# A change to a kernel

A Trainium2 kernel in raw Bass. Each change is traced through the code before it is run; then its result is given, and at the end why.

## The inputs

From the reference program:

~~~python
kernel_name = 'mk_gnn_preln_d4_gnn_r8_c5aa60'
~~~

The reference program's inputs, by name, type and shape:

~~~text
x: float32 [6250, 48]
src: int32 [206250]
dst: int32 [206250]
edge_attr_40: float32 [206250, 40]
edge_type_4: int32 [206250]
edge_type_8: int32 [206250]
edge_weight: float32 [206250]
edge_weight1: float32 [206250, 1]
node_type_119: int32 [6250]
node_vec: float32 [6250]
L0_gnn_W1: float32 [48, 40]
L0_gnn_b1: float32 [48]
L0_gnn_W2: float32 [48, 48]
L0_gnn_b2: float32 [48]
L0_gnn_emb: float32 [119, 32]
L0_gnn_adaptW: float32 [32, 32]
L0_gnn_gamma: float32 [48]
L0_gnn_beta: float32 [48]
L1_gnn_W: float32 [192, 48]
L1_gnn_b: float32 [48]
L2_gnn_weight1: float32 [8, 48, 48]
L2_gnn_weight2: float32 [8, 48, 48]
L2_gnn_bias1: float32 [48]
L2_gnn_bias2: float32 [48]
~~~

## The kernel

This version passes the check below. Parts that the changes do not touch are left out, as marked.

~~~python
import concourse.bass as bass
from concourse import mybir
from contextlib import ExitStack
import numpy as np
fp32 = mybir.dt.float32
bf16 = mybir.dt.bfloat16
i32 = mybir.dt.int32
ALU = mybir.AluOpType
ACT = mybir.ActivationFunctionType
AX = mybir.AxisListType
P = 128
N = 6250
H = 48
E = 206250
R = 40
G = 32
NTYPE = 119
NREL1, NREL2 = 4, 8
NT = -(-N // P)
NP = NT * P
T = 16
CH = T * P
NC = -(-E // CH)
EP = NC * CH
NE = NC * T
ITEMS = NC + NT - 1
# ... lines 27 to 35 left out
def allocate(nc, ctx):
    m = Memory()
    def sb(name, shape, dt=fp32):
        return ctx.enter_context(nc.sbuf_tensor(name, shape, dt))
# ... lines 40 to 49 left out
    m.acc = sb("acc", [P, NT, H + 2])
    m.emb = sb("emb_rows", [P, NT, 2 * G])
    m.mult = sb("mult", [P, NT])
    m.rdeg = sb("rdeg", [P, NT])
    m.iota = sb("iota", [P, P])
    m.node = sb("node", [P, NT])
# ... lines 56 to 59 left out
    m.sfirst = sb("sfirst", [1, NC], i32)
    m.slast = sb("slast", [1, NC], i32)
    m.dfirst = sb("dfirst", [1, NC], i32)
    m.dlast = sb("dlast", [1, NC], i32)
    m.stat = sb("stat", [P, 4, NT])
    m.square = sb("square", [P, H])
    m.zero = sb("zero_bf", [P, 512], bf16)
# ... lines 67 to 75 left out
    m.sp_turns, m.pool_turns, m.pe_turns, m.dve_turns = (
        ctx.enter_context(nc.semaphore(n)) for n in ("sp_turns", "pool_turns", "pe_turns", "dve_turns"))
# ... lines 78 to 92 left out
def over_steps(eng, total, ring, step):
# ... lines 94 to 96 left out
    with eng.Fori(1, rounds) as v:
        u = eng.snap(v, min_val=1, max_val=rounds - 1)
# ... lines 99 to 102 left out
def over_chunks(eng, chunk, ring=2):
    over_steps(eng, NC, ring, chunk)
def before(n, least):
    return isinstance(n, int) and n < least
def col(n):
    return bass.ds(n, 1) if not isinstance(n, int) else slice(n, n + 1)
def over_items(eng, k, first, last, c, item):
    at = bass.ds(c, 1) if not isinstance(c, int) else slice(c, c + 1)
    lo = eng.value_load(first[0:1, at], min_val=0, max_val=NT - 1)
    hi = eng.value_load(last[0:1, at], min_val=0, max_val=NT - 1)
    with eng.Fori(lo, hi + 1) as v:
        item(eng.snap(k, min_val=0, max_val=NC + NT), eng.snap(v, min_val=0, max_val=NT - 1))
        eng.reg_add(k, k, 1)
    return hi
def cols(c, n=T):
    return bass.ds(c * n, n) if not isinstance(c, int) else slice(c * n, (c + 1) * n)
class Chain:
    def __init__(self, eng, sem, base=0):
        self.eng, self.sem, self.base, self.n = eng, sem, base, 0
# ... lines 122 to 125 left out
def layer_norm(nc, dve, link, m, src, out, scratch, var_ready, std_ready, nth, gamma=None, beta=None):
# ... lines 127 to 129 left out
    link(nc.vector.tensor_scalar(mean, mean, -1.0 / H, None, ALU.mult))
    link(nc.vector.tensor_tensor(out, src, wide(mean), ALU.add))
    link(nc.vector.tensor_tensor(scratch, out, out, ALU.mult))
    link(nc.vector.reduce_sum(var, scratch, AX.X))
    nc.vector.tensor_scalar(var, var, 1.0 / H, EPS, ALU.mult, ALU.add).then_inc(var_ready, 1)
    dve.wait_ge(std_ready, nth)
    link(nc.vector.reciprocal(var, m.stat[:, 2, :]))
    link(nc.vector.tensor_tensor(out, out, wide(var), ALU.mult))
    if gamma is None:
        link(nc.vector.tensor_scalar(out, out, 0.0, None, ALU.max))
    else:
        feat = lambda a: a.unsqueeze(1).to_broadcast([P, NT, H])
        link(nc.vector.tensor_tensor(out, out, feat(gamma), ALU.mult))
        link(nc.vector.tensor_tensor(out, out, feat(beta), ALU.add))
def split(nc, link, hi, mid, lo, x, rest):
    link(nc.vector.tensor_copy(hi, x))
    link(nc.vector.tensor_tensor(rest, x, hi, ALU.subtract))
# ... lines 147 to 151 left out
def sort_buffers(nc, ctx, m, name):
# ... lines 153 to 163 left out
    sem = lambda n: ctx.enter_context(nc.semaphore(name + n))
    b.counted, b.summed, b.prod_ready, b.added = sem("counted"), sem("summed"), sem("prod_ready"), sem("added")
    return b
def sort_places(nc, dve, link, b, raw, bucket_raw, out):
# ... lines 168 to 170 left out
    for t in range(NT):
        link(nc.vector.tensor_scalar(b.mask, b.bucket, float(t), 0.0, ALU.is_equal, ALU.add,
                                     accum_out=b.count[:, t:t + 1]))
    nc.vector.engine_nop().then_inc(b.counted, 1)
    dve.wait_ge(b.summed, 1)
    link(nc.vector.tensor_copy(b.offset[:, :], b.before_ps[:, :]))
    link(nc.vector.tensor_tensor_scan(b.end[:, :], b.one[:, 0:NT], b.total_ps[:, :], 0.0, ALU.mult, ALU.add))
    link(nc.vector.tensor_tensor(b.offset[:, 1:NT], b.offset[:, 1:NT], b.end[:, 0:NT - 1], ALU.add))
    for t in range(NT):
        link(nc.vector.tensor_scalar(b.mask, b.bucket, float(t), None, ALU.is_equal))
        link(nc.vector.tensor_tensor_scan(b.scan, b.one, b.mask, b.offset[:, t:t + 1], ALU.mult, ALU.add))
        if t >= 2:
            dve.wait_ge(b.added, t)
        nc.vector.tensor_tensor(b.prod[t % 2], b.scan, b.mask, ALU.mult).then_inc(b.prod_ready, 1)
# ... lines 185 to 187 left out
def sort_adds(nc, pool, b):
    nc.gpsimd.memset(b.place, -1.0).then_inc(b.added, 1)
    for t in range(NT):
        pool.wait_ge(b.prod_ready, t + 1)
        pool.wait_ge(b.added, t + 1)
        nc.gpsimd.tensor_tensor(b.place, b.place, b.prod[t % 2], ALU.add).then_inc(b.added, 1)
# ... lines 194 to 199 left out
def load(nc, ctx, m, ins, dram):
    raw_src, raw_dst = raw_views(m)
    _, after, tile_a, tile_b, diff = carve(m, [NE], [NE], [NE], [NE], [NE])
    after = after.bitcast(i32)
# ... lines 204 to 207 left out
    sem = lambda n: ctx.enter_context(nc.semaphore(n))
    dst_in, rest_in, iotas, dchain, worst_ready, worst_row = (
        sem("dst_in"), sem("rest_in"), sem("iotas"), sem("load_chain"), sem("worst_ready"), sem("worst_row"))
    with nc.Block() as block:
# ... lines 212 to 220 left out
        def _(pool):
            nc.gpsimd.iota(icol[:, :], [[1, P]], 0, 0)
            nc.gpsimd.iota(inode[:, :], [[P, NT]], 0, 1)
            nc.gpsimd.iota(ibase[:, :], [[P, NT]], 0, 0).then_inc(iotas, 1)
        @block.vector
        def _(dve):
            link = Chain(dve, dchain)
            dve.wait_ge(iotas, 1)
            nc.vector.tensor_copy(m.iota[:, :], icol[:, :])
            nc.vector.tensor_copy(m.iota_bf[:, :], icol[:, :])
            nc.vector.tensor_copy(m.base[:, :], ibase[:, :])
            nc.vector.memset(m.zero[:, :], 0.0)
            nc.vector.memset(m.ones[:, :], 1.0)
            link(nc.vector.tensor_copy(m.node[:, :], inode[:, :]))
            number = m.node[:, 0:1]
            nc.vector.tensor_scalar(m.lower[:, :], m.iota[:, :], number, None, ALU.is_gt)
            nc.vector.tensor_scalar(m.ident_bf[:, :], m.iota_bf[:, :], number, None, ALU.is_equal)
            link(nc.vector.tensor_scalar(m.ident[:, :], m.iota[:, :], number, None, ALU.is_equal))
# ... lines 239 to 250 left out
def reorder(nc, ctx, m, ins, dram):
# ... lines 252 to 254 left out
    spot_all = m.acc[:, :, :].rearrange("p j f -> p (j f)")[:, 0:NE].bitcast(i32)
    spot = ctx.enter_context(nc.sbuf_tensor("spot", [P, T], i32))
    b = sort_buffers(nc, ctx, m, "r_")
    sem = lambda n: ctx.enter_context(nc.semaphore(n))
    dchain, attr_in, filled, scattered, fields_in, dst_out, placed = (
        sem("r_chain"), sem("r_attr"), sem("r_filled"), sem("r_scattered"), sem("r_fields"), sem("r_dst"), sem("r_placed"))
    buffer_free = sem("r_free")
    def flag(eng):
        return eng.value_load(m.unsorted[0:1, 0:1], min_val=0, max_val=1)
    with nc.Block() as block:
        @block.sync
        def _(sp):
            with sp.If(flag(sp)), nc.allow_non_contiguous_dma(reason="the general path"):
                sp.wait_ge(placed, 1)
                with sp.Fori(0, NC) as v:
                    c = sp.snap(v, min_val=0, max_val=NC - 1)
                    sp.wait_ge(buffer_free, c + 1)
                    sp.sem_inc(m.sp_turns, 1)
                    sp.dma_start(edge[:, :, 0:R], ins.attr.rearrange("(c p t) r -> p c t r", p=P, t=T)[:, col(c), :, :]
                                 .rearrange("p c t r -> p (c t) r")).then_inc(attr_in, 16)
                sp.wait_ge(buffer_free, NC + 1)
                with sp.Fori(0, NC) as v:
                    c = sp.snap(v, min_val=0, max_val=NC - 1)
# ... lines 278 to 282 left out
                sp.wait_ge(fields_in, 16 * NC * len(fields))
# ... lines 284 to 292 left out
        def _(dve):
            with dve.If(flag(dve)):
                link = Chain(dve, dchain)
                sort_places(nc, dve, link, b, raw_dst, spot_all, spot_all)
                nc.vector.engine_nop().then_inc(placed, 1)
                with dve.Fori(0, NC) as v:
                    c = dve.snap(v, min_val=0, max_val=NC - 1)
# ... lines 300 to 305 left out
        def _(pool):
            with pool.If(flag(pool)):
                sort_adds(nc, pool, b)
                pool.sem_inc(buffer_free, 1)
                with pool.Fori(0, NC) as v:
                    c = pool.snap(v, min_val=0, max_val=NC - 1)
                    pool.wait_ge(filled, c + 1)
                    pool.sem_inc(m.pool_turns, 1)
                    for t in range(T):
                        nc.gpsimd.indirect_dma_start(
                            out=dram.sorted, out_offset=bass.IndirectOffsetOnAxis(ap=spot[:, t:t + 1], axis=0),
                            in_=edge[:, t, :], in_offset=None).then_inc(scattered, 16)
                    pool.wait_ge(scattered, c * (16 * T) + 16 * T)
                    pool.sem_inc(buffer_free, 1)
def setup(nc, ctx, m, ins, dram):
# ... lines 321 to 325 left out
    edge0, tiles = sb("edge0", [1, NC]), sb("tiles", [1, NC])
    iitem, item, item_chunk = sb("iitem", [1, ITEMS], i32), sb("item", [1, ITEMS]), sb("item_chunk", [1, ITEMS])
    iedge = sb("iedge", [1, NC], i32)
    draw = sb("draw", [1, 2, NC], i32)
# ... lines 330 to 333 left out
    sem = lambda n: ctx.enter_context(nc.semaphore(n))
# ... lines 335 to 337 left out
    var_ready, std_ready, dchain, cut_ready, angle, item_ready, base_ready = (
        sem("var0"), sem("std0"), sem("setup_chain"), sem("cut_ready"), sem("angle"), sem("item_ready"), sem("base_ready"))
    wide48 = lambda a: a.unsqueeze(2).to_broadcast([P, NT, H])
    with nc.Block() as block:
        @block.sync
        def _(sp):
            with nc.allow_non_contiguous_dma(reason="small arrays, once"):
# ... lines 345 to 349 left out
                sp.dma_start(m.mult[:, :], ins.mult).then_inc(x_in, 16)
# ... lines 351 to 355 left out
        def _(pool):
            nc.gpsimd.iota(iedge[:, :], [[CH, NC]], 0, 0)
            nc.gpsimd.iota(iitem[:, :], [[1, ITEMS]], 0, 0).then_inc(iotas, 1)
# ... lines 359 to 361 left out
            for j in range(NT):
                nc.gpsimd.indirect_dma_start(
                    out=m.emb[:, j, :], out_offset=None, in_=dram.emb,
                    in_offset=bass.IndirectOffsetOnAxis(ap=ztype[:, j:j + 1], axis=0)).then_inc(emb_rows_in, 16)
        @block.tensor
        def _(pe):
# ... lines 368 to 371 left out
            nc.tensor.matmul(ps_base[:, :], m.ones[0:1, :], item[:, :], start=True, stop=True).then_inc(base_ready, 1)
# ... lines 373 to 378 left out
        def _(dve):
            link = Chain(dve, dchain)
# ... lines 381 to 384 left out
            link(nc.vector.scalar_tensor_tensor(m.row1[:, :], m.dstf[:, :], float(NREL1), m.row1[:, :], ALU.mult, ALU.add))
            link(nc.vector.scalar_tensor_tensor(m.row2[:, :], m.srcf[:, :], float(NREL2), m.row2[:, :], ALU.mult, ALU.add))
# ... lines 387 to 390 left out
            link(nc.vector.scalar_tensor_tensor(angles, m.w[:, :], -1.0, m.w[:, :], ALU.mult, ALU.max))
            link(nc.vector.tensor_scalar(angles, angles, CUTOFF, None, ALU.min))
            nc.vector.tensor_scalar(m.cut[:, :], angles, -float(np.pi) / CUTOFF, HALFPI,
                                    ALU.mult, ALU.add).then_inc(angle, 1)
            link(nc.vector.tensor_scalar(inside, m.w[:, :], CUTOFF, 0.5, ALU.is_lt, ALU.mult))
            dve.wait_ge(cut_ready, 1)
            link(nc.vector.scalar_tensor_tensor(m.cut[:, :], m.cut[:, :], 1.0, inside, ALU.add, ALU.mult))
            dve.wait_ge(iotas, 1)
            nc.vector.tensor_copy(item[:, :], iitem[:, :])
            link(nc.vector.tensor_copy(edge0[:, :], iedge[:, :]))
            grid = m.work[0:1, 0:NC * NT].rearrange("p (c b) -> p c b", b=NT)
            tile_end = b.end[0:1, :].unsqueeze(1).to_broadcast([1, NC, NT])
            for out in (m.sfirst, m.slast):
                if out is m.slast:
                    link(nc.vector.tensor_scalar(edge0[:, :], edge0[:, :], float(CH - 1), None, ALU.add))
                link(nc.vector.tensor_tensor(grid, tile_end, edge0[0:1, :].unsqueeze(2).to_broadcast([1, NC, NT]),
# ... lines 407 to 409 left out
            link(nc.vector.tensor_tensor(tiles[:, :], tiles[:, :], item[:, 0:NC], ALU.add))
            grid = m.work[0:1, 0:(ITEMS * NC + 1) // 2 * 1].bitcast(bf16)[:, 0:ITEMS * NC].rearrange("p (k c) -> p k c", c=NC)
            link(nc.vector.tensor_tensor(grid, tiles[0:1, :].unsqueeze(1).to_broadcast([1, ITEMS, NC]),
                                         item[0:1, :].unsqueeze(2).to_broadcast([1, ITEMS, NC]), ALU.is_lt))
            link(nc.vector.reduce_sum(item_chunk[:, :], grid, AX.X))
            link(nc.vector.tensor_copy(m.ichunk[:, :], item_chunk[:, :]))
            link(nc.vector.tensor_tensor(item[:, :], item[:, :], item_chunk[:, :], ALU.subtract))
            nc.vector.tensor_copy(m.itile[:, :], item[:, :]).then_inc(item_ready, 1)
            dve.wait_ge(base_ready, 1)
            link(nc.vector.tensor_scalar(m.ibase[:, :], ps_base[:, :], float(P), None, ALU.mult))
# ... lines 420 to 423 left out
            link(nc.vector.tensor_tensor(rows[:, :, 0:H], m.h[:, :, :], wide48(m.mult[:, :]), ALU.mult))
            dve.wait_ge(emb_rows_in, 16 * NT)
            link(nc.vector.tensor_copy(rows[:, :, H:H + G], m.emb[:, :, G:2 * G]))
            link(nc.vector.tensor_copy(rows[:, :, H + G], m.mult[:, :]))
# ... lines 428 to 432 left out
def layer0_edges(nc, ctx, m, ins, dram):
    attr, dr0, dr1, onehot, z, rec0, rec1 = carve(
        m, [4, 512], [CH], [CH], [CH // 2], [2, 512], [T, REC], [T, REC])
    onehot = onehot.bitcast(bf16)
# ... lines 437 to 441 left out
    pb = lambda n, s: ctx.enter_context(nc.psum_tensor(n, s, fp32))
# ... lines 443 to 445 left out
    sem = lambda n: ctx.enter_context(nc.semaphore(n))
# ... lines 447 to 450 left out
    onehot_ready, onehot_free, chunk_items = sem("onehot_ready"), sem("onehot_free"), sem("chunk_items")
# ... lines 452 to 455 left out
    with nc.Block() as block:
        @block.sync
        def _(sp):
# ... lines 459 to 463 left out
            def loads(dst_row, attributes):
                def chunk(c, u, s):
                    if not before(c, 2):
                        sp.wait_ge(chunk_items, c - 1)
                        sp.sem_inc(m.sp_turns, 1)
                    sp.dma_start(drow[s], dst_row.rearrange("(c e) -> c e", e=CH)[col(c), :]
                                 .to_broadcast([P, CH])).then_inc(drow_in[s], 16)
                    for g in range(4):
                        if not before(c, 1):
                            sp.wait_ge(z_ready, c * 4 + (g - 3))
                            sp.sem_inc(m.sp_turns, 1)
                        attributes(c, g)
                over_chunks(sp, chunk)
            unsorted = sp.value_load(m.unsorted[0:1, 0:1], min_val=0, max_val=1)
            def whole_quarter(c, g):
                sp.dma_start(attr[0:R, g, :], laid[:, col(c), g, :].rearrange("r c e -> r (c e)")).then_inc(attr_in[g], 16)
            def tile_by_tile(c, g):
# ... lines 481 to 484 left out
                sp.sem_inc(attr_in[g], 16)
# ... lines 486 to 490 left out
        def _(pe):
            pe.wait_ge(weights_in, 48)
            pe.wait_ge(ones_set, 1)
            pe.sem_inc(onehot_free, 2)
            with pe.register("k_edges") as k:
                pe.reg_mov(k, 0)
                def chunk(c, u, s):
                    def hidden(g):
                        pe.wait_ge(attr_in[g], c * 16 + 16)
                        pe.sem_inc(m.pe_turns, 1)
                        if not (before(c, 1) and g < 2):
                            pe.wait_ge(silu_done, c * 4 + (g - 1))
                            pe.sem_inc(m.pe_turns, 1)
                        nc.tensor.matmul(z_ps[0:H, g % 2, :], w1T[:, :], attr[0:R, g, :],
                                         start=True, stop=True).then_inc(z_ready, 1)
                    def gates(g):
# ... lines 507 to 509 left out
                        for t in range(4):
                            last = nc.tensor.matmul(gate_ps[:, 4 * g + t, 0:H], z[0:H + 1, g % 2, t * P:(t + 1) * P],
                                                    w2T[:, :], start=True, stop=True)
                        if g == 3:
                            last.then_inc(gate_ready, 1)
# ... lines 515 to 521 left out
                    for b in range(4):
                        nc.tensor.matmul(rows_ps[:, 4 * b:4 * b + 4, :].rearrange("p t f -> p (t f)"),
                                         m.zero[:, 0:P], m.zero[:, :], start=True, stop=False)
                    def item(k, j):
                        for half in (0, 1):
                            pe.wait_ge(onehot_ready, k * 2 + (half + 1))
                            for t in range(half * T // 2, (half + 1) * T // 2):
                                for a in range(3):
                                    last = nc.tensor.matmul(
                                        rows_ps[:, t, 0:TW], onehot[:, t * P:(t + 1) * P],
                                        m.t0[:, col(j), a, 0:TW].rearrange("p j f -> p (j f)"), start=False, stop=False)
                            last.then_inc(onehot_free, 1)
                    over_items(pe, k, m.dfirst, m.dlast, c, item)
                    for b in range(4):
                        last = nc.tensor.matmul(rows_ps[:, 4 * b:4 * b + 4, :].rearrange("p t f -> p (t f)"),
                                                m.zero[:, 0:P], m.zero[:, :], start=False, stop=True)
                    last.then_inc(rows_ready, 1)
# ... lines 539 to 553 left out
        def _(dve):
            nc.vector.memset(z[0:64, :, :], 1.0).then_inc(ones_set, 1)
            with dve.register("k_edges") as k:
                dve.reg_mov(k, 0)
                def chunk(c, u, s):
                    dve.wait_ge(drow_in[s], u * 16 + 16)
                    def item(k, j):
                        for half in (0, 1):
                            part = slice(half * CH // 2, (half + 1) * CH // 2)
                            dve.wait_ge(onehot_free, k * 2 + (half + 1))
                            nc.vector.tensor_scalar(onehot[:, part], drow[s][:, part], m.node[:, col(j)], None,
                                                    ALU.is_equal).then_inc(onehot_ready, 1)
                    over_items(dve, k, m.dfirst, m.dlast, c, item)
# ... lines 567 to 573 left out
                    nc.vector.tensor_tensor(rec[s][:, :, H:2 * H], rows_ps[:, :, 0:H],
                                            m.cut[:, cols(c)].unsqueeze(2).to_broadcast([P, T, H]),
                                            ALU.mult).then_inc(rows_scaled, 1)
                    dve.wait_ge(gate_ready, c + 1)
                    dve.wait_ge(rows_scaled, c + 1)
                    nc.vector.tensor_tensor(rec[s][:, :, 0:H], gate_ps[:, :, 0:H], rec[s][:, :, H:2 * H],
                                            ALU.mult).then_inc(rec_ready, 1)
                over_chunks(dve, chunk)
        @block.gpsimd
        def _(pool):
            def chunk(c, u, s):
                pool.wait_ge(rec_ready, c + 1)
                pool.wait_ge(rows_copied, c + 1)
                pool.sem_inc(m.pool_turns, 1)
                for t in range(T):
                    nc.gpsimd.indirect_dma_start(
                        out=dram.rec, out_offset=bass.IndirectOffsetOnAxis(ap=place[s][:, t:t + 1], axis=0),
                        in_=rec[s][:, t, :], in_offset=None).then_inc(scattered[s], 16)
            over_chunks(pool, chunk)
            pool.wait_ge(scattered[0], 16 * T * ((NC + 1) // 2))
            pool.wait_ge(scattered[1], 16 * T * (NC // 2))
def layer0_sums(nc, ctx, m, dram):
    PART = H + 2
# ... lines 597 to 600 left out
    rec, onehot, onehotT = (r0, r1, r2, r3), [tiles(a) for a in (o0, o1, o2, o3)], [tiles(a) for a in (t0, t1)]
# ... lines 602 to 606 left out
    local, adapt, total = sb("local", [P, 2, T]), sb("adapt", [P, 2, T]), sb("total", [P, PART])
    pb = lambda n, s, d=fp32: ctx.enter_context(nc.psum_tensor(n, s, d))
    tr_ps, emb_ps, sum_ps = pb("tr_ps", [P, 2, T, P], bf16), pb("emb_ps", [P, 2, T, G]), pb("sum_ps", [P, 2, 512])
    sem = lambda n: ctx.enter_context(nc.semaphore(n))
    rec_in = [sem(f"rec_in{i}") for i in range(4)]
    ones_set, local_ready, onehot_ready, tr_ready, tr_copied, kept, emb_ready = (
        sem("c_ones"), sem("c_local"), sem("c_onehot"), sem("c_tr"), sem("c_copied"), sem("c_kept"), sem("c_emb"))
    prod_ready, adapt_ready, scaled_ready, msg_ready, sum_ready, total_ready, acc_done = (
        sem("c_prod"), sem("c_adapt"), sem("c_scaled"), sem("c_msg"), sem("c_sum"), sem("c_total"), sem("c_acc"))
    hi_ready, rest_ready, mid_ready, lo_ready = sem("c_hi"), sem("c_rest"), sem("c_mid"), sem("c_lo")
    RING = 4
    HALF = (slice(0, T // 2), slice(T // 2, T))
    with nc.Block() as block:
        @block.sync
        def _(sp):
            def item(k, u, s):
                c = sp.value_load(m.ichunk[0:1, col(k)], min_val=0, max_val=NC - 1)
                if not before(k, 4):
                    sp.wait_ge(msg_ready, k * 2 - 6)
                    sp.sem_inc(m.sp_turns, 1)
                    sp.wait_ge(kept, k * 3 - 9)
                    sp.sem_inc(m.sp_turns, 1)
                sp.dma_start(rec[s % RING].rearrange("p t f -> p (t f)"),
                             dram.rec.rearrange("(c p t) f -> p c (t f)", p=P, t=T)[:, col(c), :]
                             .rearrange("p c f -> p (c f)")).then_inc(rec_in[s % RING], 16)
            over_steps(sp, ITEMS, RING, item)
        def arrived(eng, k, u, s):
            eng.wait_ge(rec_in[s % RING], u * 16 + 16)
        @block.vector
        def _(dve):
# ... lines 637 to 639 left out
            nc.vector.memset(m.acc[:, :, :], 0.0).then_inc(acc_done, 1)
            nc.vector.engine_nop().then_inc(ones_set, 1)
            def build(k, u, s):
                arrived(dve, k, u, s)
                nc.vector.tensor_scalar(local[:, s % 2, :], rec[s % RING][:, :, SRC], m.ibase[:, col(k)], None,
                                        ALU.subtract).then_inc(local_ready, 1)
                dve.wait_ge(local_ready, k + 1)
                if not before(k, 4):
                    dve.wait_ge(sum_ready, k - 3)
                for g in (0, 1):
                    nc.vector.tensor_tensor(onehot[s % RING][:, HALF[g], :],
                                            m.iota_bf[:, :].unsqueeze(1).to_broadcast([P, T // 2, P]),
                                            local[:, s % 2, HALF[g]].unsqueeze(2).to_broadcast([P, T // 2, P]),
                                            ALU.is_equal).then_inc(onehot_ready, 1)
            def adapted(k, s):
                r = rec[s % RING]
# ... lines 656 to 658 left out
                nc.vector.tensor_tensor(prod[s % 2], emb_ps[:, s % 2, :, :], r[:, :, 2 * H:2 * H + G],
                                        ALU.mult).then_inc(prod_ready, 1)
# ... lines 661 to 666 left out
            def add_up(k, s, j):
                dve.wait_ge(sum_ready, k + 1)
                dve.wait_ge(acc_done, k + 1)
                nc.vector.reduce_sum(total[:, :], sum_ps[:, s % 2, 0:3 * PART].rearrange("p (a f) -> p f a", f=PART),
                                     AX.X).then_inc(total_ready, 1)
                dve.wait_ge(total_ready, k + 1)
                acc = m.acc[:, col(j), :].rearrange("p j f -> p (j f)")
                nc.vector.tensor_tensor(acc, acc, total[:, :], ALU.add).then_inc(acc_done, 1)
            def item_tile(k):
                return dve.value_load(m.itile[0:1, col(k)], min_val=0, max_val=NT - 1)
            def item(k, u, s):
# ... lines 678 to 684 left out
                if not before(k, 3):
                    add_up(k - 3, s + 1, j)
            over_steps(dve, ITEMS, RING, item)
            end = ITEMS % RING
# ... lines 689 to 691 left out
            for k in (3, 2, 1):
                add_up(ITEMS - k, end + 4 - k, item_tile(ITEMS - k))
        @block.gpsimd
        def _(pool):
            pool.wait_ge(ones_set, 1)
            def message(k, s):
                r = rec[s % RING]
# ... lines 699 to 701 left out
                nc.gpsimd.tensor_tensor(scaled[s % 2], r[:, :, H:2 * H],
                                        adapt[:, s % 2, :].unsqueeze(2).to_broadcast([P, T, H]),
                                        ALU.mult).then_inc(scaled_ready, 1)
                nc.gpsimd.tensor_copy(msg[s % 2][:, :, H], r[:, :, 2 * H + G]).then_inc(msg_ready, 1)
                pool.wait_ge(scaled_ready, k + 1)
                nc.gpsimd.tensor_tensor(msg[s % 2][:, :, 0:H], scaled[s % 2], r[:, :, 0:H],
                                        ALU.add).then_inc(msg_ready, 1)
# ... lines 709 to 714 left out
            def item(k, u, s):
# ... lines 716 to 718 left out
            over_steps(pool, ITEMS, RING, item)
            rest_of(ITEMS - 1, ITEMS % RING + 3)
        @block.scalar
        def _(act):
            act.wait_ge(ones_set, 1)
            def high_part(k, s):
                act.wait_ge(msg_ready, k * 2 + 2)
                if not before(k, 2):
                    act.wait_ge(sum_ready, k - 1)
# ... lines 728 to 731 left out
            def item(k, u, s):
                c = act.value_load(m.ichunk[0:1, col(k)], min_val=0, max_val=NC - 1)
# ... lines 734 to 736 left out
                for to, field in ((s_src, SRC), (s_row1, ROW1), (s_w, WEIGHT)):
                    nc.scalar.copy(to[:, cols(c)], rec[s % RING][:, :, field]).then_inc(kept, 1)
# ... lines 739 to 746 left out
                    high_part(k - 1, s + 3)
            over_steps(act, ITEMS, RING, item)
            end = ITEMS % RING
            middle_part(ITEMS - 2, end + 2)
            high_part(ITEMS - 1, end + 3)
            middle_part(ITEMS - 1, end + 3)
        @block.tensor
        def _(pe):
            def sums(k, s):
                pe.wait_ge(lo_ready, k + 1)
                if not before(k, 2):
                    pe.wait_ge(acc_done, k)
                for t in range(T):
                    last = nc.tensor.matmul(sum_ps[:, s % 2, 0:3 * PART], onehot[s % RING][:, t, :],
                                            parts[s % 2][:, t, :, :].rearrange("p a f -> p (a f)"),
                                            start=(t == 0), stop=(t == T - 1))
                last.then_inc(sum_ready, 1)
            def item(k, u, s):
                if not before(k, 3):
                    sums(k - 3, s + 1)
                for g in (0, 1):
                    pe.wait_ge(onehot_ready, k * 2 + (g + 1))
                    if not before(k, 2):
                        pe.wait_ge(tr_copied, k * 2 + (g - 3))
                    for t in range(T)[HALF[g]]:
                        last = nc.tensor.transpose(tr_ps[:, s % 2, t, :], onehot[s % RING][:, t, :], m.ident_bf[:, :])
                    last.then_inc(tr_ready, 1)
                j = pe.value_load(m.itile[0:1, col(k)], min_val=0, max_val=NT - 1)
                if not before(k, 2):
                    pe.wait_ge(prod_ready, k - 1)
                for g in (0, 1):
                    pe.wait_ge(tr_copied, k * 2 + (g + 1))
                    for t in range(T)[HALF[g]]:
                        for a in range(3):
                            last = nc.tensor.matmul(emb_ps[:, s % 2, t, :], onehotT[s % 2][:, t, :],
                                                    m.emb3[:, col(j), a * G:(a + 1) * G].rearrange("p j f -> p (j f)"),
                                                    start=(a == 0), stop=(a == 2))
                last.then_inc(emb_ready, 1)
            over_steps(pe, ITEMS, RING, item)
            for k in (3, 2, 1):
                sums(ITEMS - k, ITEMS % RING + 4 - k)
RING = 4
def tile_of(a, j):
    return a[:, col(j), :].rearrange("p j f -> p (j f)")
def finished_tiles(eng, done, last, step):
    lo = eng.snap(done, min_val=0, max_val=NT - 1)
    with eng.If(lo < last):
        with eng.Fori(lo, last) as v:
            step(eng.snap(v, min_val=0, max_val=NT - 2))
        eng.reg_mov(done, last)
def tile_norm(nc, dve, link, m, j, h, var_ready, std_ready):
    x, square = tile_of(m.x, j), m.square[:, :]
    mean, var, std = (m.stat[:, i, col(j)] for i in (0, 1, 2))
    link(nc.vector.reduce_sum(mean, x, AX.X))
    link(nc.vector.tensor_scalar(mean, mean, -1.0 / H, None, ALU.mult))
    link(nc.vector.tensor_scalar(h, x, mean, None, ALU.add))
    link(nc.vector.tensor_tensor(square, h, h, ALU.mult))
    link(nc.vector.reduce_sum(var, square, AX.X))
    nc.vector.tensor_scalar(var, var, 1.0 / H, EPS, ALU.mult, ALU.add).then_inc(var_ready, 1)
    dve.wait_ge(std_ready, j + 1)
    link(nc.vector.reciprocal(var, std))
    return nc.vector.tensor_scalar(h, h, var, 0.0, ALU.mult, ALU.max)
def tile_root(nc, act, m, j, var_ready, std_ready):
    act.wait_ge(var_ready, j + 1)
    nc.scalar.activation(m.stat[:, 2, col(j)], m.stat[:, 1, col(j)], ACT.Sqrt).then_inc(std_ready, 1)
def gather_sums(nc, ctx, m, name, table, rows, weight, key, first, last_tile, nodes):
    *got, onehot, rest = carve(m, *[[T, H]] * RING, [T, P], [WORK - RING * T * H - T * P])
    node = nodes(nc, ctx, m, rest)
    sb = lambda n, s, d=fp32: ctx.enter_context(nc.sbuf_tensor(name + n, s, d))
    row = [sb(f"row{i}", [P, T], i32) for i in range(RING)]
    local = sb("local", [P, T])
# ... lines 818 to 825 stand in the diff
        def _(sp):
            node.sync(sp)
        @block.scalar
        def _(act):
            node.scalar_begins(act)
            done = ctx.enter_context(act.register(name + "act_done"))
            act.reg_mov(done, 0)
            def finished(c):
                last = act.value_load(last_tile[0:1, col(c)], min_val=0, max_val=NT - 1)
                finished_tiles(act, done, last, lambda j: node.scalar(act, j))
            def chunk(c, u, s):
                if not before(u, 1):
                    act.wait_ge(gathered[s], u * (16 * T))
                nc.scalar.copy(row[s][:, :], rows[:, cols(c)]).then_inc(row_ready, 1)
                if not before(c, RING):
                    finished(c - RING)
            over_chunks(act, chunk, RING)
            for c in range(NC - RING, NC):
                finished(c)
            node.scalar(act, NT - 1)
        @block.gpsimd
        def _(pool):
# ... lines 848 to 854 stand in the diff
                        out=got[s][:, t, :], out_offset=None, in_=table,
                        in_offset=bass.IndirectOffsetOnAxis(ap=row[s][:, t:t + 1], axis=0)).then_inc(gathered[s], 16)
            over_chunks(pool, chunk, RING)
        @block.vector
# ... lines 859 to 867 stand in the diff
                    dve.wait_ge(gathered[s], u * (16 * T) + 16 * T)
                    dve.sem_inc(m.dve_turns, 1)
                    def item(k, j):
# ... lines 871 to 912 stand in the diff
assert NG * GN == NT
def node_layer1(nc, ctx, m, ins, dram):
    scratch, hT, y = carve(m, [NT, H], [GN, P], [GN, NREL1 * H])
    sb = lambda n, s, d=fp32: ctx.enter_context(nc.sbuf_tensor(n, s, d))
    gamma, beta, w = sb("gamma", [P, H]), sb("beta", [P, H]), sb("w_rel", [H, NREL1 * H])
    pb = lambda n, s: ctx.enter_context(nc.psum_tensor(n, s, fp32))
    hT_ps, y_ps = pb("hT_ps", [P, 8, P]), pb("y_ps", [P, 8, 256])
    sem = lambda n: ctx.enter_context(nc.semaphore(n))
    in_sem, var_ready, std_ready, dchain, h_ready = sem("n1_in"), sem("n1_var"), sem("n1_std"), sem("n1_chain"), sem("n1_h")
    tr_ready, tr_copied, y_ready, y_copied, y_out = sem("n1_tr"), sem("n1_trc"), sem("n1_y"), sem("n1_yc"), sem("n1_out")
    wide = lambda a: a.unsqueeze(2).to_broadcast([P, NT, H])
    with nc.Block() as block:
        @block.sync
        def _(sp):
            sp.dma_start(gamma[:, :], ins.gamma.to_broadcast([P, H])).then_inc(in_sem, 16)
            sp.dma_start(beta[:, :], ins.beta.to_broadcast([P, H])).then_inc(in_sem, 16)
            sp.dma_start(w[:, :].rearrange("i (r o) -> i r o", o=H), ins.W.rearrange("(r i) o -> i r o", i=H)).then_inc(in_sem, 16)
            for q in range(NG):
                sp.wait_ge(y_copied, q + 1)
                sp.dma_start(dram.tab1.rearrange("(j p r) f -> p j (r f)", p=P, r=NREL1)[:, q * GN:(q + 1) * GN, :],
                             y).then_inc(y_out, 16)
            sp.wait_ge(y_out, 16 * NG)
        @block.scalar
        def _(act):
            for n in (1, 2, 3):
                square_root(nc, act, m, var_ready, std_ready, n)
        @block.vector
        def _(dve):
            link = Chain(dve, dchain)
            total, count = m.stat[:, 3, :], m.stat[:, 1, :]
            dve.wait_ge(in_sem, 48)
            link(nc.vector.tensor_scalar(total, m.acc[:, :, H], 1e-8, None, ALU.max))
            link(nc.vector.reciprocal(total, total))
            link(nc.vector.tensor_tensor(m.acc[:, :, 0:H], m.acc[:, :, 0:H], wide(total), ALU.mult))
            link(nc.vector.tensor_tensor(m.acc[:, :, 0:H], m.acc[:, :, 0:H], m.h[:, :, :], ALU.add))
            layer_norm(nc, dve, link, m, m.acc[:, :, 0:H], m.h[:, :, :], scratch, var_ready, std_ready, 1,
                       gamma[:, :], beta[:, :])
            link(nc.vector.tensor_tensor(m.x[:, :, :], m.x[:, :, :], m.h[:, :, :], ALU.add))
            nc.vector.tensor_scalar(count, m.acc[:, :, H + 1], 1.0, None, ALU.max).then_inc(var_ready, 1)
            dve.wait_ge(std_ready, 2)
            link(nc.vector.reciprocal(m.rdeg[:, :], m.stat[:, 2, :]))
            layer_norm(nc, dve, link, m, m.x[:, :, :], m.h[:, :, :], scratch, var_ready, std_ready, 3)
            nc.vector.engine_nop().then_inc(h_ready, 1)
            for q in range(NG):
                dve.wait_ge(tr_ready, q + 1)
                nc.vector.tensor_copy(hT[0:H, :, :], hT_ps[0:H, 0:GN, :]).then_inc(tr_copied, 1)
                dve.wait_ge(y_ready, q + 1)
                if q:
                    dve.wait_ge(y_out, 16 * q)
                nc.vector.tensor_copy(y, y_ps[:, 0:GN, 0:NREL1 * H]).then_inc(y_copied, 1)
        @block.tensor
        def _(pe):
            pe.wait_ge(h_ready, 1)
            for q in range(NG):
                for t in range(GN):
                    last = nc.tensor.transpose(hT_ps[0:H, t, :], m.h[:, q * GN + t, :], m.ident[:, :])
                last.then_inc(tr_ready, 1)
                pe.wait_ge(tr_copied, q + 1)
                if q:
                    pe.wait_ge(y_copied, q)
                for t in range(GN):
                    last = nc.tensor.matmul(y_ps[:, t, 0:NREL1 * H], hT[0:H, t, :], w[:, :], start=True, stop=True)
                last.then_inc(y_ready, 1)
class Node:
    tensor = None
def layer2_table(ins, dram):
    def nodes(nc, ctx, m, work):
        NPAIR = NREL2 // 2
        hT, mid, y = work[:, 0:P], work[:, P:5 * P], work[:, 5 * P:5 * P + NREL2 * H]
        h = work[:, 5 * P + NREL2 * H:5 * P + NREL2 * H + H]
        sb = lambda n, s, d=fp32: ctx.enter_context(nc.sbuf_tensor(n, s, d))
        bias = sb("n2_bias", [P, H])
        wa, wb, ba = sb("wa", [H, NREL2 * H]), sb("wb", [2 * H, NPAIR, 2 * H]), sb("ba", [2 * H, 1])
        pb = lambda n: ctx.enter_context(nc.psum_tensor(n, [P, 512], fp32))
        hT_ps, mid_ps, y_ps = pb("n2_hT_ps"), pb("mid_ps"), pb("n2_y_ps")
        sem = lambda n: ctx.enter_context(nc.semaphore(n))
        in_sem, z_ready, var_ready, std_ready, dchain, h_ready = (
# ... lines 990 to 993 left out
        node = Node()
        def sync(sp):
# ... lines 996 to 1002 left out
            with sp.Fori(0, NT) as v:
                j = sp.snap(v, min_val=0, max_val=NT - 1)
                sp.wait_ge(y_moved, j + 2)
                sp.sem_inc(m.sp_turns, 1)
                sp.dma_start(tile_of(dram.tab2.rearrange("(j p r) f -> p j (r f)", p=P, r=NREL2), j), y).then_inc(y_free, 16)
            sp.wait_ge(y_free, 16 * NT + 16)
        def scalar_begins(act):
            act.wait_ge(in_sem, 80)
            act.sem_inc(tr_copied, 1)
            act.sem_inc(y_moved, 1)
# ... lines 1013 to 1025 left out
        def vector(dve, j):
            link = Chain(dve, dchain, j * 8)
            link(nc.vector.tensor_tensor(tile_of(m.x, j), tile_of(m.x, j), tile_of(m.acc[:, :, 0:H], j), ALU.add))
            link(nc.vector.tensor_tensor(tile_of(m.x, j), tile_of(m.x, j), bias[:, :], ALU.add))
            dve.wait_ge(tr_copied, j + 1)
            tile_norm(nc, dve, link, m, j, h, var_ready, std_ready).then_inc(h_ready, 1)
            assert link.n == 8
        def tensor_begins(pe):
            pe.wait_ge(in_sem, 80)
        def tensor(pe, j):
            pe.wait_ge(h_ready, j + 1)
            pe.sem_inc(m.pe_turns, 1)
            nc.tensor.transpose(hT_ps[0:H, 0:P], h, m.ident[:, :]).then_inc(tr_ready, 1)
            pe.wait_ge(tr_copied, j + 2)
            for r in range(NPAIR):
                last = nc.tensor.matmul(mid_ps[0:2 * H, r * P:(r + 1) * P], wa[:, 2 * H * r:2 * H * (r + 1)], hT[0:H, :],
                                        start=True, stop=True)
            last.then_inc(mid_ready, 1)
            pe.wait_ge(mid_done, j + 1)
            pe.wait_ge(y_moved, j + 1)
            for r in range(NPAIR):
                last = nc.tensor.matmul(y_ps[:, 2 * H * r:2 * H * (r + 1)], mid[0:2 * H, r * P:(r + 1) * P], wb[:, r, :],
                                        start=True, stop=True)
            last.then_inc(y_ready, 1)
        node.sync, node.scalar_begins, node.scalar = sync, scalar_begins, scalar
        node.vector_begins, node.vector, node.tensor_begins, node.tensor = vector_begins, vector, tensor_begins, tensor
        return node
    return nodes
def layer3_table(ins, dram):
    def nodes(nc, ctx, m, work):
        bias = ctx.enter_context(nc.sbuf_tensor("n3_bias", [P, H], fp32))
        sem = lambda n: ctx.enter_context(nc.semaphore(n))
        in_sem, var_ready, std_ready, dchain, tab_out, h_ready = (
            sem("n3_in"), sem("n3_var"), sem("n3_std"), sem("n3_chain"), sem("n3_out"), sem("n3_h"))
        node = Node()
        def sync(sp):
            sp.dma_start(bias[:, :], ins.bias2.to_broadcast([P, H])).then_inc(in_sem, 16)
            with sp.Fori(0, NT) as v:
                j = sp.snap(v, min_val=0, max_val=NT - 1)
                sp.wait_ge(h_ready, j + 1)
                sp.sem_inc(m.sp_turns, 1)
                sp.dma_start(tile_of(dram.tab3.rearrange("(j p) f -> p j f", p=P), j), tile_of(m.h, j)).then_inc(tab_out, 16)
# ... lines 1068 to 1074 left out
        def vector(dve, j):
            link = Chain(dve, dchain, j * 10)
            sums = tile_of(m.acc[:, :, 0:H], j)
            link(nc.vector.tensor_tensor(sums, sums, bias[:, :], ALU.add))
            link(nc.vector.tensor_scalar(sums, sums, 0.0, None, ALU.max))
            link(nc.vector.tensor_tensor(tile_of(m.x, j), tile_of(m.x, j), sums, ALU.add))
            link(tile_norm(nc, dve, link, m, j, tile_of(m.h, j), var_ready, std_ready))
            assert link.n == 10
            nc.vector.tensor_scalar(tile_of(m.h, j), tile_of(m.h, j), m.rdeg[:, col(j)], None, ALU.mult).then_inc(h_ready, 1)
        node.sync, node.scalar_begins, node.scalar = sync, scalar_begins, scalar
        node.vector_begins, node.vector = vector_begins, vector
        return node
    return nodes
def result(out):
    def nodes(nc, ctx, m, work):
        sem = lambda n: ctx.enter_context(nc.semaphore(n))
        dchain, x_ready, stored = sem("f_chain"), sem("f_ready"), sem("stored")
        node = Node()
        def sync(sp):
            with sp.Fori(0, NT) as v:
                j = sp.snap(v, min_val=0, max_val=NT - 1)
                sp.wait_ge(x_ready, j + 1)
                sp.sem_inc(m.sp_turns, 1)
                sp.dma_start(tile_of(out.rearrange("(j p) f -> p j f", p=P), j), tile_of(m.x, j)).then_inc(stored, 16)
# ... lines 1099 to 1101 left out
        def vector(dve, j):
            link = Chain(dve, dchain, j)
            sums = tile_of(m.acc[:, :, 0:H], j)
            link(nc.vector.tensor_scalar(sums, sums, m.rdeg[:, col(j)], None, ALU.mult))
            nc.vector.tensor_tensor(tile_of(m.x, j), tile_of(m.x, j), sums, ALU.add).then_inc(x_ready, 1)
        node.sync, node.scalar_begins, node.scalar, node.vector_begins, node.vector = (
            sync, nothing, nothing, nothing, vector)
        return node
    return nodes
def gnn(nc, ins, out):
# ... lines 1112 to 1115 left out
    dram.rec = nc.dram_tensor("records", [EP, REC], fp32).ap()
# ... lines 1117 to 1140 left out
def kernel(x, src, dst, edge_attr_40, edge_type_4, edge_type_8, edge_weight, edge_weight1, node_type_119, node_vec,
# ... lines 1142 to 1152 left out
    def by_chunk(a):
        return a.reshape(NC, P, T).transpose(1, 0, 2).reshape(P, NE)
# ... lines 1155 to 1158 left out
    laid = {
        "x": padded(x, NP), "src": by_chunk(padded(src, EP, N)), "dst": dst_natural[:EP].reshape(NC, P, T).transpose(0, 2, 1).reshape(EP),
        "dst_laid": by_chunk(dst_natural[:EP]), "dst_after": by_chunk(dst_natural[1:]),
        "attr": attr, "attrT": attr.reshape(NC, P, T, R).transpose(3, 0, 2, 1).reshape(R, EP),
        "type4": by_chunk(padded(edge_type_4, EP)), "type8": by_chunk(padded(edge_type_8, EP)),
        "w": by_chunk(padded(edge_weight, EP)), "w1": by_chunk(padded(_np.asarray(edge_weight1).reshape(-1), EP)),
        "ztype": by_tile(padded(node_type_119, NP)), "mult": by_tile(padded(node_vec, NP)),
# ... lines 1166 to 1183 left out
~~~

## The check

Each version is built for the chip and then run in the instruction-level simulator with its race detector on. The run must end, and the outputs must be finite and agree with the reference within bounds. A version can fail by a data race, a semaphore race, a deadlock, NaN or inf, wrong values, a read of memory that it has not written, or a refusal by the build. The simulator fills memory that was never written with NaN and refuses most reads of bytes that still belong to an earlier tile.

## Change 1, to the kernel above

~~~diff
--- before.py
+++ after.py
@@ -818,8 +818,8 @@
     sum_ps = ctx.enter_context(nc.psum_tensor(name + "sum_ps", [P, H], fp32))
     sem = lambda n: ctx.enter_context(nc.semaphore(name + n))
     gathered = [sem(f"gathered{i}") for i in range(RING)]
-    row_ready, got_used, onehot_ready, sum_ready, acc_done, dchain, weight_ready = (
-        sem("row_ready"), sem("got_used"), sem("onehot"), sem("sum"), sem("acc"), sem("chain"), sem("weight_ready"))
+    row_ready, got_used, onehot_ready, onehot_free, acc_done, dchain, weight_ready = (
+        sem("row_ready"), sem("got_used"), sem("onehot"), sem("free"), sem("acc"), sem("chain"), sem("weight_ready"))
     now = sb("now", [P, 2, T])
     with nc.Block() as block:
         @block.sync
@@ -848,7 +848,7 @@
             def chunk(c, u, s):
                 pool.wait_ge(row_ready, c + 1)
                 if not before(c, RING):
-                    pool.wait_ge(got_used, c - (RING - 1))
+                    pool.wait_ge(got_used, c - (RING - 2))
                 pool.sem_inc(m.pool_turns, 1)
                 for t in range(T):
                     nc.gpsimd.indirect_dma_start(
@@ -859,9 +859,16 @@
         def _(dve):
             nc.vector.memset(m.acc[:, :, :], 0.0).then_inc(acc_done, 1)
             node.vector_begins(dve)
-            with dve.register(name + "k") as k, dve.register(name + "dve_done") as done:
-                dve.reg_mov(k, 0)
-                dve.reg_mov(done, 0)
+            with (dve.register(name + "k") as k, dve.register(name + "dve_done") as done,
+                  dve.register(name + "dve_last") as last, dve.register(name + "dve_tile") as tile):
+                for r in (k, done, last, tile):
+                    dve.reg_mov(r, 0)
+                def add_up(k):
+                    j = dve.snap(tile, min_val=0, max_val=NT - 1)
+                    dve.wait_ge(onehot_free, k * 4 + 4)
+                    dve.wait_ge(acc_done, k + 1)
+                    acc = tile_of(m.acc[:, :, 0:H], j)
+                    nc.vector.tensor_tensor(acc, acc, sum_ps[:, :], ALU.add).then_inc(acc_done, 1)
                 def chunk(c, u, s):
                     nc.vector.tensor_copy(now[:, s % 2, :], weight[:, cols(c)]).then_inc(weight_ready, 1)
                     dve.wait_ge(weight_ready, c + 1)
@@ -871,42 +878,55 @@
                         nc.vector.tensor_scalar(local[:, :], key[:, cols(c)], m.base[:, bass.ds(j, 1)], None,
                                                 ALU.subtract).then_inc(dchain, 1)
                         dve.wait_ge(dchain, k + 1)
-                        for t in range(T):
-                            last = nc.vector.tensor_scalar(onehot[:, t, :], m.iota[:, :], local[:, t:t + 1],
-                                                           now[:, s % 2, t:t + 1], ALU.is_equal, ALU.mult)
-                            if t % 4 == 3:
-                                last.then_inc(onehot_ready, 1)
-                        dve.wait_ge(sum_ready, k + 1)
-                        dve.wait_ge(acc_done, k + 1)
-                        acc = m.acc[:, bass.ds(j, 1), 0:H].rearrange("p j f -> p (j f)")
-                        nc.vector.tensor_tensor(acc, acc, sum_ps[:, :], ALU.add).then_inc(acc_done, 1)
-                    last = over_items(dve, k, first, last_tile, c, item)
-                    nc.vector.engine_nop().then_inc(got_used, 1)
+                        for g in range(4):
+                            if g == 3:
+                                add_up(k)
+                            dve.wait_ge(onehot_free, k * 4 + (g + 1))
+                            for t in range(g * T // 4, (g + 1) * T // 4):
+                                last = nc.vector.tensor_scalar(onehot[:, t, :], m.iota[:, :], local[:, t:t + 1],
+                                                               now[:, s % 2, t:t + 1], ALU.is_equal, ALU.mult)
+                            last.then_inc(onehot_ready, 1)
+                        dve.wait_ge(onehot_ready, k * 4 + 4)
+                        dve.sem_inc(m.dve_turns, 1)
+                        dve.reg_mov(tile, j)
+                    hi = over_items(dve, k, first, last_tile, c, item)
                     dve.wait_ge(acc_done, dve.snap(k, min_val=1, max_val=NC + NT) + 1)
                     dve.sem_inc(m.dve_turns, 1)
-                    finished_tiles(dve, done, last, lambda j: node.vector(dve, j))
+                    nc.vector.engine_nop().then_inc(got_used, 1)
+                    finished_tiles(dve, done, dve.snap(last, min_val=0, max_val=NT - 1), lambda j: node.vector(dve, j))
+                    dve.reg_mov(last, hi)
                 over_chunks(dve, chunk, RING)
+                add_up(dve.snap(k, min_val=1, max_val=NC + NT))
+                dve.wait_ge(acc_done, dve.snap(k, min_val=1, max_val=NC + NT) + 2)
+                dve.sem_inc(m.dve_turns, 1)
+                finished_tiles(dve, done, dve.snap(last, min_val=0, max_val=NT - 1), lambda j: node.vector(dve, j))
                 node.vector(dve, NT - 1)
         @block.tensor
         def _(pe):
             if node.tensor:
                 node.tensor_begins(pe)
-            with pe.register(name + "k") as k, pe.register(name + "pe_done") as done:
-                pe.reg_mov(k, 0)
-                pe.reg_mov(done, 0)
+            for g in range(4):
+                nc.tensor.matmul(sum_ps[:, :], m.zero[:, 0:P], m.zero[:, 0:H], start=True, stop=True).then_inc(onehot_free, 1)
+            with (pe.register(name + "k") as k, pe.register(name + "pe_done") as done,
+                  pe.register(name + "pe_last") as last):
+                for r in (k, done, last):
+                    pe.reg_mov(r, 0)
                 def chunk(c, u, s):
                     def item(k, j):
-                        for t in range(T):
-                            if t % 4 == 0:
-                                pe.wait_ge(onehot_ready, k * 4 + (t // 4 + 1))
-                            last = nc.tensor.matmul(sum_ps[:, :], onehot[:, t, :], got[s][:, t, :],
-                                                    start=(t == 0), stop=(t == T - 1))
-                        last.then_inc(sum_ready, 1)
-                    last = over_items(pe, k, first, last_tile, c, item)
+                        pe.wait_ge(acc_done, k + 2)
+                        for g in range(4):
+                            pe.wait_ge(onehot_ready, k * 4 + (g + 1))
+                            for t in range(g * T // 4, (g + 1) * T // 4):
+                                mm = nc.tensor.matmul(sum_ps[:, :], onehot[:, t, :], got[s][:, t, :],
+                                                      start=(t == 0), stop=(t == T - 1))
+                            mm.then_inc(onehot_free, 1)
+                    hi = over_items(pe, k, first, last_tile, c, item)
                     if node.tensor:
-                        finished_tiles(pe, done, last, lambda j: node.tensor(pe, j))
+                        finished_tiles(pe, done, pe.snap(last, min_val=0, max_val=NT - 1), lambda j: node.tensor(pe, j))
+                        pe.reg_mov(last, hi)
                 over_chunks(pe, chunk, RING)
                 if node.tensor:
+                    finished_tiles(pe, done, pe.snap(last, min_val=0, max_val=NT - 1), lambda j: node.tensor(pe, j))
                     node.tensor(pe, NT - 1)
 GN = 7
 NG = NT // GN
~~~

### Trace

1. Hunks in order.
- `sum_ready` becomes `onehot_free`; the semaphore count is unchanged.
- Pool waits `got_used` at `c - 2` instead of `c - 3`.
- DVE gains registers `last` and `tile`, and `add_up(k)` on `sum_ps` and `m.acc`.
- DVE items build `onehot` in four groups, with `add_up(k)` before group 3 and an `onehot_ready` wait at the end.
- `got_used` moves after the `acc_done` wait. `finished_tiles` uses the previous chunk's `hi`. A tail is added.
- PE gains four zero matmuls, an `acc_done` wait, per-group increments of `onehot_free`, and the same one-chunk delay of node work.

2. New operands. The zero matmul is `m.zero[:, 0:P]` by `m.zero[:, 0:H]`, bf16 [128,128] and [128,48], into fp32 `sum_ps` [128,48]. That is 192 bytes, inside one bank. `m.zero` comes from `nc.vector.memset(m.zero[:, :], 0.0)` in `load`, an earlier block, and layer 0 already multiplies by it. With `start=True, stop=True` each one overwrites, so old bank contents do not matter. `add_up` has one PSUM input and one SBUF input on DVE, as the old addition had.

3. Python names. Does `last = nc.vector.tensor_scalar(...)` clobber the register? It is assigned inside `item`, so it is local there. `chunk` does not assign `last`, so `dve.snap(last, ...)` and `dve.reg_mov(last, hi)` see the register. On PE the matmul is named `mm`. The parameter `k` of `add_up` shadows the register on purpose, and every caller passes a snapped value.

4. Trip k=0. PE issues four zero matmuls, taking `onehot_free` to 4. DVE groups 0, 1 and 2 wait for 1, 2 and 3. Then `add_up(0)` waits `onehot_free` 4 and `acc_done` 1 (the memset), and adds zeros into tile 0, since `tile` is 0; `acc_done` becomes 2. Group 3 waits 4 and `onehot_ready` reaches 4. PE item 0 waits `acc_done` 2, then `onehot_ready` 1 to 4, and takes `onehot_free` to 8. The added product is finite zero.

5. Trip k=1, and middle k=70. Group 0 at k=1 waits 5, which is item 0's group 0 matmuls finished, so those four `onehot` tiles are free. Groups 1 and 2 wait 6 and 7. `add_up(1)` waits 8 and `acc_done` 2, and adds item 0's sum to the tile that `dve.reg_mov(tile, j)` stored at the end of item 0. At k=70 group g waits 281+g; the count is 4+4*69=280 after item 69's predecessors, so 281+g is item 69's group g. `add_up(70)` waits 284, all of item 69. The constants fit.

6. Is `sum_ps` touched by two engines at once? PE item k starts only at `acc_done` k+2, the completion of `add_up(k)`. DVE reads only at `onehot_free` 4k+4, when every matmul up to item k-1 has completed; the Trainium skill's TensorE page says matmuls complete in program order, so one increment on a group's last matmul covers the group. Each side waits for the other. The `n2` PSUM tensors are whole 2 KiB banks written by matmuls confined to one bank, so `sum_ps` does not share with them.

7. Is there a cycle? PE item k needs `add_up(k)`, which needs PE item k-1 and sits before group 3. DVE group 3 needs only item k-1. At the item's end `dve.wait_ge(onehot_ready, k * 4 + 4)` waits on DVE's own increments. No wait points forward.

8. Rewrites of `local` and `now` once stood behind `sum_ready`. The new wait for `onehot_ready` 4k+4 holds until the last build completes, and builds run in one strict FIFO. So item k+1's write of `local` and the next copy into `now` come after all their readers.

9. Can a gather overwrite `got[s]` while PE still reads it? At the end of chunk c only items before chunk c's last are known done, so `got_used` no longer covers chunk c itself. It does cover chunk c-1: every chunk has at least one item, `lo` to `hi + 1`, and its last `add_up` waits for all earlier items. Pool at c=4 waits for 2, the end of chunk 1, so chunk 0's matmuls have finished reading `got[0]`. At c=100 it waits 98, the end of chunk 97, which covers chunk 96 in the same slot 0. The changed constant matches exactly. The nop follows DVE's waits, so the order reaches Pool. The gather itself is still awaited by DVE before any `onehot_ready` that PE uses.

10. Node work. After chunk c, K items are built and `add_up` has run K times, so `acc_done` is K+1, the value waited for. The sums of items 0 to K-2 are in `m.acc`. The tiles processed are below the previous chunk's `hi`, and their items all lie in chunks up to c-1, at most K-2. For c=0 the register is 0, so nothing runs. The current tile `hi` is never finished early, so a late addition cannot fall on a normalised tile.

11. Does ScalarE hang on the delay? It copies row c, then runs `finished(c - 4)`, which needs DVE and PE node work done at the end of chunk c-3. Chunk c-3 needs row c-3, already copied, and gather c-3, which needs `got_used` c-5, earlier still. PE node work at chunk c-3 follows its items, whose builds and `add_up` calls DVE has issued before its own node work. `vector(j)` waits for `tr_copied` from `scalar(j - 1)`; ScalarE reaches it having needed only rows and gathers already available. The lines of `node.scalar` are left out, but their trigger set is unchanged.

12. Tail. With NC=101 and K items, `add_up(K)` waits `onehot_free` 4K+4, all matmuls, and `acc_done` K+1, then raises it to K+2, which the next line awaits. Then tiles below the last `hi` and tile NT-1 run on DVE and, where `node.tensor` exists, on PE. ScalarE's final `finished(NC - 1)` finds both partners. With no node tensor, PE needs no last-tile work and the DVE wait still covers its matmuls.

13. Semaphore order. `onehot_free` is raised only by PE and `acc_done` only by DVE, both monotone and never cleared. Gather increments for slot s at c+4 cannot come before DVE passed its wait for c, since Pool needs `got_used` c+2. Register pressure rises by two on DVE and one on PE; the limit is not shown, and no printed line indicates a refusal.

14. Weighing. No fault was met. The riskiest access is Pool's overwrite of `got[s]` behind a weaker `got_used`; `pool.wait_ge(got_used, c - (RING - 2))` closes it. Next is DVE's read of `sum_ps`, closed by `pe.wait_ge(acc_done, k + 2)`. The forecast is that the version should pass, with a small remainder for register limits and omitted lines.

Verdict before the run: it passes the check (chance of passing: 88 in 100).

### Result

The version passed the check.

## Why change 1 passed

A near version failed with a semaphore race:

~~~text
SemaphoreRace: DVE (I-7472) waits for semaphore $214 l1_free >= 1, which can be met by PE (I-9241) (incremented it to 1) and also by PE (I-9242) (incremented it to 4): on hardware the wait may pass after either.
~~~

From that version to this one:

~~~diff
--- before.py
+++ after.py
@@ -906,6 +906,6 @@
             if node.tensor:
                 node.tensor_begins(pe)
-            nc.tensor.matmul(sum_ps[:, :], m.zero[:, 0:P], m.zero[:, 0:H], start=True, stop=True).then_inc(onehot_free, 1)
-            pe.sem_inc(onehot_free, 3)
+            for g in range(4):
+                nc.tensor.matmul(sum_ps[:, :], m.zero[:, 0:P], m.zero[:, 0:H], start=True, stop=True).then_inc(onehot_free, 1)
             with (pe.register(name + "k") as k, pe.register(name + "pe_done") as done,
                   pe.register(name + "pe_last") as last):
~~~

The easiest place to break is the seeding of `onehot_free`. DVE waits for 1, 2 and 3 before its first three groups, then for 4 before it reads `sum_ps`.

Here `for g in range(4):` issues four zero matmuls, each ending in `.then_inc(onehot_free, 1)`. The Trainium skill's TensorE page says matmuls start and complete in program order, so each value from 1 to 4 has one setter.

The near version had one such matmul and then `pe.sem_inc(onehot_free, 3)`. Its message says that `l1_free >= 1` can be met by one PE instruction (to 1) or by the next (to 4). The PSUM page gives the reason: sequencer-only instructions wait for earlier work to be dispatched, not completed. The rule that a wait may not also be met by an increment ordered neither after the wait nor after the increments that the wait counted comes from the check and the message.

In the near version a wait for 4 would still need both increments, and the early waits guard an `onehot` that no matmul has yet read. Harm on a chip is therefore unlikely (not run).

Later values hold by the same completion order, with `pe.wait_ge(acc_done, k + 2)` keeping PE off `sum_ps` until `add_up(k)` has read it. For `got`, `c - (RING - 2)` supplies the extra chunk that the delayed sum needs.

The trace in hindsight. The forecast was right. Steps 4 to 6 and 9 decide it: four matmul increments seed 4, group g at k=70 waits for 281+g, and Pool at c=4 waits for 2. These recount correctly.

Step 13's reason, "raised only by PE", also fits the near version that raced. What separates the two is that every increment of `onehot_free` rides on a matmul; step 4 states the seeding but does not test this.

The pass settles step 13's doubt about registers as far as the build goes. Step 6 rested on an unprinted PSUM placement, and step 11 partly on the left-out body of `node.scalar`.

To carry over. When a semaphore is seeded with several credits that are awaited one by one, check that each increment is ordered after the one before it or after the wait that the earlier one meets, for instance by riding on an engine instruction that completes in order; a sequencer `sem_inc` behind a matmul, with no wait between them, can overtake it, even though both are issued by the same engine.
